# A change to a kernel

A Trainium2 kernel in Tile. Each change is traced through the code before it is run; then its result is given, and at the end why.

## The inputs

From the reference program:

~~~python
kernel_name = 'mk_macaron_d1_jaxref_r8_e16eb8'
_drawn_inputs = setup_inputs
def setup_inputs(seed: int=0):
    np.random.seed(seed)
    _w = jnp.asarray
    def _L0_attn_setup():
        import jax, jax.numpy as jnp
        import numpy as np
        B, S, E, H, G = (2, 256, 256, 16, 4)
        D = E // H
        key = jax.random.key(seed)
        ks = jax.random.split(key, 7)
        scale = 1.0 / np.sqrt(E)
        x = jax.random.normal(ks[0], (B, S, E), dtype=jnp.float32)
        Wq = jax.random.normal(ks[1], (H, E, D), dtype=jnp.float32) * scale
        bq = jax.random.normal(ks[2], (H, D), dtype=jnp.float32) * 0.02
        Wk = jax.random.normal(ks[3], (G, E, D), dtype=jnp.float32) * scale
        bk = jax.random.normal(ks[4], (G, D), dtype=jnp.float32) * 0.02
        Wv = jax.random.normal(ks[5], (G, E, D), dtype=jnp.float32) * scale
        bv = jax.random.normal(ks[6], (G, D), dtype=jnp.float32) * 0.02
        return {'x': x, 'Wq': Wq, 'bq': bq, 'Wk': Wk, 'bk': bk, 'Wv': Wv, 'bv': bv}
    _L0_attn_in = _L0_attn_setup()
    def _L0_ffn_setup():
        import jax, jax.numpy as jnp
        import numpy as np
        D_MODEL = 256
        D_EXPERT = 1024
        EPS = 1e-08
        def ternary_quant(w):
            scale = jnp.mean(jnp.abs(w)) + EPS
            q = jnp.clip(jnp.round(w / scale), -1.0, 1.0) * scale
            return w + jax.lax.stop_gradient(q - w)
        key = jax.random.key(seed)
        k_x, k_up, k_gate, k_down = jax.random.split(key, 4)
        std_in = 1.0 / np.sqrt(D_MODEL)
        std_exp = 1.0 / np.sqrt(D_EXPERT)
        return {'x': jax.random.normal(k_x, (4, 256, D_MODEL), dtype=jnp.float32), 'W_up': jax.random.normal(k_up, (D_EXPERT, D_MODEL), dtype=jnp.float32) * std_in, 'W_gate': jax.random.normal(k_gate, (D_EXPERT, D_MODEL), dtype=jnp.float32) * std_in, 'W_down': jax.random.normal(k_down, (D_MODEL, D_EXPERT), dtype=jnp.float32) * std_exp}
    _L0_ffn_in = _L0_ffn_setup()
    _d = {'L0_attn_x': _L0_attn_in['x'], 'L0_attn_Wq': _L0_attn_in['Wq'], 'L0_attn_bq': _L0_attn_in['bq'], 'L0_attn_Wk': _L0_attn_in['Wk'], 'L0_attn_bk': _L0_attn_in['bk'], 'L0_attn_Wv': _L0_attn_in['Wv'], 'L0_attn_bv': _L0_attn_in['bv'], 'L0_ffn_W_up': _L0_ffn_in['W_up'], 'L0_ffn_W_gate': _L0_ffn_in['W_gate'], 'L0_ffn_W_down': _L0_ffn_in['W_down']}
    _x0 = _d['L0_attn_x']
    _d['L0_attn_x'] = jax.random.normal(jax.random.fold_in(jax.random.key(seed), 1), (16, 256, 256), dtype=_x0.dtype)
    del _x0
    return _d
def setup_inputs(seed=0):
    import zlib
    import numpy as np
    out = dict(_drawn_inputs(seed))
    spreads = {}
    factors = {'L0_attn_bq': 8.0, 'L0_attn_bk': 8.0}
    for name, (base, spread) in spreads.items():
        noise = np.random.default_rng([zlib.crc32(name.encode()), seed]).standard_normal(out[name].shape)
        drawn = base * np.exp(spread * noise) if base else spread * noise
        out[name] = jnp.asarray(drawn.astype(out[name].dtype))
    for name, factor in factors.items():
        out[name] = (out[name] * factor).astype(out[name].dtype)
    return out
~~~

## The kernel

This version passes the check below.

~~~python
from contextlib import ExitStack
import concourse.bass as bass
import concourse.tile as tile
from concourse import mybir
from concourse.masks import make_identity
from concourse._compat import with_exitstack
F32 = mybir.dt.float32
F16 = mybir.dt.float16
BF16 = mybir.dt.bfloat16
I32 = mybir.dt.int32
AF = mybir.ActivationFunctionType
ALU = mybir.AluOpType
AX = mybir.AxisListType
PSUM = bass.MemoryType.PSUM
DRAM = bass.MemoryType.DRAM
P = 128
LN_EPS = 1e-5
TERNARY_EPS = 1e-8
MASK = 61440.0
QTOP = 2.0**12
MROW = 2.0**15
WTOP = 2.0**14
AHEAD = 6
SILU = 4
LAG_NORM = 7.0
DOWN_AT = 3
DOWN_GAP = 2
LAG_DOWN = 3.0
NACT = 2
NCUT = 4
PINF1 = 1
TDA = 0
PINA = 0
PINM = 1
NWARM = 17
NWARM2 = 3
NACT0 = 2
EARLY_F = 3
EARLY_A = 2
LAG_LOAD0 = 12.0
LAG_ROWS0 = 5.0
HP_PARTS = 1000
HP_CAUSAL = 0
HP_NORM = 0
HP_FFN = 0
TD = 2
TDS = 1
DS = 1
C_QUERIES = 14
C_SPLIT = 13
C_TOP = 9
C_MOST = 5
LAG_NORM0 = 10.0
DOWN_AT0 = 5
DOWN_GAP0 = 1
QKV_LEAD = 11
LAG_ANORM = 6.0
LAG_LOAD = 12.0
GAP_PEAK = 1.0
PEAKS = 2
LAG_PARTS = 1.5
LAG_ROWS = 4.0
G1 = 1
G2 = 1
G3 = 1
GAP_EXP = 1.0
LAG_MAX = 5.0
LAG_PROB = 3.0
PACE = 1.2
PACE_START = 10.0
NORM = 1024.0
HALF = NORM / 2
@with_exitstack
def macaron_kernel(
    ctx: ExitStack,
    tc: tile.TileContext,
    x: bass.AP,
    w_upT: bass.AP,
    w_gateT: bass.AP,
    w_downT: bass.AP,
    w_qkv: bass.AP,
    b_qkv: bass.AP,
    out: bass.AP,
):
    nc = tc.nc
    B, S, E = x.shape
    F = w_upT.shape[1]
    G, D = 4, 16
    H = E // D
    EC, FC = E // P, F // P
    TT = 512 // P
    NSB = B * S // 512
    NP = 4
    KP = NP * D
    KR = KP + 32
    U = S // 4
    PLAIN, EVEN, ODD = range(3)
    scale = 1.0 / D**0.5
    assert S == 2 * P and H * D == E
    box = {"in_order": False}
    class Engine:
        def __init__(self, engine):
            self.engine = engine
        def __getattr__(self, name):
            fn = getattr(self.engine, name)
            if not callable(fn):
                return fn
            def issue(*args, **kwargs):
                ins = fn(*args, **kwargs)
                if box["in_order"]:
                    tc.keep_in_program_order(ins)
                return ins
            return issue
    vector, scalar, gpsimd, tensor = (Engine(e) for e in (nc.vector, nc.scalar, nc.gpsimd, nc.tensor))
    x_t = x.rearrange("(n s) (t p) e -> n p (s t) e", s=2, t=2)
    out_t = out.rearrange("(n s) (t p) e -> n p (s t) e", s=2, t=2)
    const = ctx.enter_context(tc.tile_pool(name="const", bufs=1))
    small = ctx.enter_context(tc.tile_pool(name="small", bufs=4))
    psum = ctx.enter_context(tc.tile_pool(name="psum", bufs=8, space=PSUM))
    def bank(shape, name, dtype=F32):
        t = psum.tile([P, 2048 // mybir.dt.size(dtype)], dtype, tag="ps", name=name)
        n = 1
        for d in shape[1:]:
            n *= d
        v = t[: shape[0], :n]
        if len(shape) == 3:
            v = v.rearrange("p (a b) -> p a b", a=shape[1])
        elif len(shape) == 4:
            v = v.rearrange("p (a b c) -> p a b c", a=shape[1], b=shape[2])
        return v
    xs = [const.tile([P, TT, E], F32, tag=f"x{n}", name=f"x{n}") for n in range(NSB)]
    tu = const.tile([P, EC, F], F16, tag="tu", name="tu")
    tg = const.tile([P, EC, F], F16, tag="tg", name="tg")
    td = const.tile([P, FC, E], F16, tag="td", name="td")
    bqkv = const.tile([P, 3], F32, tag="bqkv", name="bqkv")
    wparts = const.tile([P, 2, EC, 3 * P], F16, tag="wparts", name="wparts")
    unscale = const.tile([P, 3], F32, tag="unscale", name="unscale")
    exp_scale = const.tile([P, 1], F32, tag="exp_scale", name="exp_scale")
    fp = ctx.enter_context(tc.tile_pool(name="fp", bufs=3))
    ap_ = ctx.enter_context(tc.tile_pool(name="ap", bufs=2))
    NBUF = 3
    NVAL = 3
    raw = [const.tile([P, H * S // 2], F32, tag=f"Qs{i}", name=f"Qs{i}") for i in range(NBUF)]
    wu = raw[0].rearrange("p (c f) -> p c f", c=EC)
    wg = raw[1].rearrange("p (c f) -> p c f", c=EC)
    wd = raw[2].rearrange("p (c e) -> p c e", c=FC)
    QS = [r.bitcast(F16).rearrange("p (t h q) -> p t h q", t=2, h=H) for r in raw]
    wqkv = ap_.tile([P, 3, 512], F32, tag="pT", name="wqkv", bufs=3)[:, :EC, : 3 * P]
    def load_x(n):
        nc.sync.dma_start(xs[n], x_t[n])
    for s in range(2):
        nc.sync.dma_start(xs[0][:, 2 * s : 2 * s + 2], x_t[0][:, 2 * s : 2 * s + 2])
    for w, w_t in ((wu, w_upT), (wg, w_gateT)):
        for i in range(NCUT):
            cut = slice(i * F // NCUT, (i + 1) * F // NCUT)
            nc.sync.dma_start(w[:, :, cut], w_t.rearrange("(c p) f -> p c f", p=P)[:, :, cut])
    load_x(1)
    nc.sync.dma_start(wd, w_downT.rearrange("(c p) e -> p c e", p=P))
    def load_rest():
        nc.sync.dma_start(wqkv, w_qkv.rearrange("(c p) f -> p c f", p=P))
        nc.sync.dma_start(bqkv, b_qkv)
        for n in range(2, NSB):
            load_x(n)
    ident = const.tile([P, P], F32, tag="ident", name="ident")
    make_identity(nc, ident)
    identh = const.tile([P, P], F16, tag="identh", name="identh")
    ones = const.tile([P, P], F32, tag="ones", name="ones")
    vector.memset(ones, 1.0)
    neg_half = const.tile([P, TT], F32, tag="neg_half", name="neg_half")
    vector.memset(neg_half, -0.5)
    def warm(n, name):
        if n:
            pw = bank([P, P], f"warm_{name}")
            for _ in range(n):
                tensor.matmul(pw, ones, ones, start=True, stop=True)
    def pin(yes, ins):
        if yes:
            tc.keep_in_program_order(ins)
    lnp = ctx.enter_context(tc.tile_pool(name="lnp", bufs=2))
    hp = ctx.enter_context(tc.tile_pool(name="hp", bufs=2))
    dram = ctx.enter_context(tc.tile_pool(name="dram", bufs=2, space=DRAM))
    Ks = [const.tile([KR + 3, G, 3, S], F16, tag=f"ks{i}", name=f"ks{i}") for i in range(NBUF)]
    VT = [const.tile([P, TT, G, 32], F32, tag=f"vt{i}", name=f"vt{i}") for i in range(NVAL)]
    def constant_rows():
        c = ap_.tile([P, 2, 1536], F16, tag="pT", name="constant_rows", bufs=3)
        k, v = c[:, 0, : 3 * S], c[:, 1, :P]
        gpsimd.memset(k[KP:KR], 0.0)
        ku = k[KP:KR].rearrange("p (v u k) -> p v u k", v=3, k=U)
        for which, base in ((EVEN, 0), (ODD, 32)):
            gpsimd.affine_select(
                out=ku[:, which], in_=ku[:, which], pattern=[[0, S // U], [-1, U]],
                compare_op=ALU.is_ge, fill=-MASK, base=base, channel_multiplier=1,
            )
        gpsimd.memset(k[KR : KR + 3], -MROW)
        gpsimd.memset(v[KP:KR], 0.0)
        vj = v[KP:KR].rearrange("p (j b) -> p j b", b=4)
        gpsimd.affine_select(
            out=vj, in_=vj, pattern=[[1, 32], [0, 4]], compare_op=ALU.not_equal,
            fill=MASK, base=0, channel_multiplier=-1,
        )
        box["keys"], box["queries"] = k, v
    def constant_keys():
        for to in Ks:
            nc.sync.dma_start(
                to[KP : KR + 3].rearrange("p g v k -> p g (v k)"),
                box["keys"][KP : KR + 3].unsqueeze(1).to_broadcast([KR + 3 - KP, G, 3 * S]),
            )
    def constant_values():
        for v in VT:
            gpsimd.memset(v, 0.0)
            gpsimd.memset(v[:, :, :, D : D + 1], 1.0)
    def constant_queries():
        for to in QS:
            nc.sync.dma_start(
                to[KP:KR].rearrange("p t h q -> p (t h) q"),
                box["queries"][KP:KR].unsqueeze(1).to_broadcast([32, 2 * H, P]),
            )
    def total(acc, part, first, last):
        tensor.matmul(acc, ones, part, start=first, stop=last)
    def affine(name, acc, factor, eps):
        to = const.tile([P, 1], F32, tag=name, name=name)
        vector.tensor_scalar(to, acc, factor / (E * F), eps, ALU.mult, ALU.add)
        return to
    def half_sign(engine, to, w):
        engine.tensor_scalar(to, w, 0.0, 0.5, ALU.is_ge, ALU.subtract)
    def ternary(t, size, cut, sign):
        vector.scalar_tensor_tensor(t, size, cut, sign, ALU.is_gt, ALU.mult)
    def norm_stages(n, name, factor, finish, early=False):
        xn = lnp.tile([P, TT, E], F32, tag="xn", name=f"xn_{name}", bufs=1)
        mv = small.tile([P, TT, nc.vector.BN_AGGR_DIM], F32, tag="mv", name=f"mv_{name}")
        rstd = small.tile([P, TT], F32, tag="rstd", name=f"rstd_{name}")
        def stats():
            st = small.tile([P, TT, nc.vector.BN_STATS_DIM], F32, tag="st", name=f"st_{name}")
            for t in range(TT):
                pin(PINA if name[0] == "a" else PINF1 if name in ("f0_1", "f0_2") else 0, vector.bn_stats(st[:, t, :], xs[n][:, t, :]))
            for t in range(TT):
                vector.bn_aggr(mv[:, t, :], st[:, t, :])
            ve = small.tile([P, TT], F32, tag="ve", name=f"ve_{name}")
            vector.tensor_scalar(
                ve, mv[:, :, 1], LN_EPS, 1.0 / (factor * factor), ALU.add, ALU.mult
            )
            gpsimd.tensor_tensor(rstd, ve, neg_half, ALU.pow)
        def normalize():
            on_scalar = NACT0 if early else NACT
            shift = small.tile([P, TT], F32, tag="shift", name=f"shift_{name}")
            vector.scalar_tensor_tensor(shift, mv[:, :, 0], -1.0, rstd, ALU.mult, ALU.mult)
            for t in range(TT):
                if t < on_scalar:
                    scalar.activation(
                        xn[:, t, :], xs[n][:, t, :], AF.Identity,
                        bias=shift[:, t : t + 1], scale=rstd[:, t : t + 1],
                    )
                else:
                    vector.tensor_scalar(
                        xn[:, t, :], xs[n][:, t, :], mv[:, t, 0:1], rstd[:, t : t + 1],
                        ALU.subtract, ALU.mult,
                    )
        return [stats, normalize] + [lambda f=f: f(xn) for f in finish]
    def ffn_norm(n, name, tag="xT", early=False):
        parts = lnp.tile([P, 2, EC, TT, P], F16, tag="xparts", name=f"xparts_{name}")
        xT = lnp.tile([P, 2 * EC * TT, P], F16, tag=tag, name=f"xT_{name}", bufs=2 if tag == "xT" else 1)
        def high(xn):
            scalar.copy(parts[:, 0].rearrange("p c t e -> p t c e"), xn.rearrange("p t (c e) -> p t c e", c=EC))
        def low(xn):
            gpsimd.tensor_tensor(
                parts[:, 1].rearrange("p c t e -> p t c e"),
                xn.rearrange("p t (c e) -> p t c e", c=EC),
                parts[:, 0].rearrange("p c t e -> p t c e"), ALU.subtract,
            )
            nc.sync.dma_start(xT, parts.rearrange("p a c t e -> p (a c t e)"), transpose=True)
        view = xT.rearrange("p (a c t) q -> p a c (t q)", a=2, c=EC)
        return view, norm_stages(n, name, NORM, [high, low], early)
    class EarlyNorm:
        def __init__(self, n, name):
            self.n, self.name = n, name
            xT = lnp.tile([P, 2 * EC * TT, P], F16, tag="xT", name=f"xT_{name}")
            self.view = xT.rearrange("p (a c t) q -> p a c (t q)", a=2, c=EC)
            self.xn = lnp.tile([P, TT, E], F32, tag="xn", name=f"xn_{name}", bufs=1)
            self.mv = small.tile([P, TT, nc.vector.BN_AGGR_DIM], F32, tag="mv", name=f"mv_{name}")
            self.rstd = small.tile([P, TT], F32, tag="rstd", name=f"rstd_{name}")
            self.st = small.tile([P, TT, nc.vector.BN_STATS_DIM], F32, tag="st", name=f"st_{name}")
            self.ve = small.tile([P, TT], F32, tag="ve", name=f"ve_{name}")
            self.banks = {}
        def stats(self, tokens):
            for t in tokens:
                vector.bn_stats(self.st[:, t, :], xs[self.n][:, t, :])
        def scales(self, lo, hi):
            for t in range(lo, hi):
                vector.bn_aggr(self.mv[:, t, :], self.st[:, t, :])
            vector.tensor_scalar(
                self.ve[:, lo:hi], self.mv[:, lo:hi, 1], LN_EPS, 1.0 / (NORM * NORM), ALU.add, ALU.mult
            )
            gpsimd.tensor_tensor(self.rstd[:, lo:hi], self.ve[:, lo:hi], neg_half[:, lo:hi], ALU.pow)
        def shift(self, lo, hi):
            self.by = small.tile([P, TT], F32, tag="shift", name=f"shift_{self.name}")
            vector.scalar_tensor_tensor(
                self.by[:, lo:hi], self.mv[:, lo:hi, 0], -1.0, self.rstd[:, lo:hi], ALU.mult, ALU.mult
            )
        def by_vector(self, t):
            vector.tensor_scalar(
                self.xn[:, t, :], xs[self.n][:, t, :], self.mv[:, t, 0:1], self.rstd[:, t : t + 1],
                ALU.subtract, ALU.mult,
            )
        def by_scalar(self, t):
            scalar.activation(
                self.xn[:, t, :], xs[self.n][:, t, :], AF.Identity,
                bias=self.by[:, t : t + 1], scale=self.rstd[:, t : t + 1],
            )
        def transpose(self, c, tokens):
            if c not in self.banks:
                self.banks[c] = bank([P, TT, P], f"xt_{self.name}_{c}")
            for t in tokens:
                tensor.transpose(self.banks[c][:, t, :], self.xn[:, t, c * P : (c + 1) * P], ident)
        def high(self, c):
            scalar.copy(self.view[:, 0, c, :], self.banks[c].rearrange("p t q -> p (t q)"))
        def low(self, c):
            vector.tensor_tensor(
                self.view[:, 1, c, :], self.banks[c].rearrange("p t q -> p (t q)"),
                self.view[:, 0, c, :], ALU.subtract,
            )
    waiting = []
    def later(k, fn):
        waiting.append([k, fn])
    def urgent(yes, fn):
        if not yes:
            return fn
        def wrapped(*args):
            with tc.high_priority(yes):
                fn(*args)
        return wrapped
    def tick():
        nonlocal waiting
        due = []
        keep = []
        for w in waiting:
            w[0] -= 1
            (due if w[0] <= 0 else keep).append(w)
        waiting = keep
        for w in due:
            w[1]()
    def stagger(stages, gaps=None):
        at = 0
        for i, s in enumerate(stages):
            if i == 0:
                s()
            else:
                at += gaps[i - 1] if gaps else 1
                later(at, s)
    scales = {}
    ffn_ready = {}
    def ffn_prepare(key):
        n, p = key
        view, stages = ffn_norm(n, f"f{p}_{n}", early=p == 0 and n < EARLY_F)
        ffn_ready[key] = view
        return stages
    hidden = {}
    def products(key, f, w, acc):
        for c in range(EC):
            for a in range(2):
                tensor.matmul(
                    acc, w[:, c, f * P : (f + 1) * P], ffn_ready[key][:, a, c, :],
                    start=(c == 0 and a == 0), stop=(c == EC - 1 and a == 1),
                )
    class Unit:
        def __init__(self, key, f):
            self.key, self.f = key, f
            self.name = f"{key[1]}_{key[0]}_{f}"
            if f == 0:
                hidden[key] = hp.tile([P, FC, 2, 512], F16, tag="hT", name=f"hT_{key[1]}_{key[0]}")
            self.hT = hidden[key]
        def up(self):
            self.u = bank([P, 512], f"u_{self.name}")
            products(self.key, self.f, tu, self.u)
        def gate(self):
            self.g = bank([P, 512], f"g_{self.name}")
            products(self.key, self.f, tg, self.g)
        def curve(self):
            self.th = fp.tile([P, 512], F32, tag="th", name=f"th_{self.name}")
            if self.key in order[:SILU]:
                scalar.activation(self.th, self.u, AF.Silu, scale=scales["one_u"])
            else:
                scalar.activation(self.th, self.u, AF.Tanh, scale=scales["half_u"])
        def join(self):
            self.h = fp.tile([P, 512], F32, tag="h", name=f"h_{self.name}")
            if self.key in order[:SILU]:
                vector.scalar_tensor_tensor(self.h, self.g, scales["per_u"], self.th, ALU.mult, ALU.mult)
            else:
                tmp = fp.tile([P, 512], F32, tag="tmp", name=f"tmp_{self.name}")
                vector.scalar_tensor_tensor(tmp, self.th, 1.0, self.u, ALU.add, ALU.mult)
                vector.scalar_tensor_tensor(
                    self.h, self.g, 0.25 / (HALF * HALF), tmp, ALU.mult, ALU.mult
                )
        def high(self):
            scalar.copy(self.hT[:, self.f, 0, :], self.h)
        def low(self):
            gpsimd.tensor_tensor(self.hT[:, self.f, 1, :], self.h, self.hT[:, self.f, 0, :], ALU.subtract)
    def ffn_unit(key, f):
        unit = Unit(key, f)
        unit.up()
        unit.gate()
        unit.curve()
        unit.join()
        def split():
            unit.high()
            unit.low()
        later(1, urgent(HP_FFN, split))
    def ffn_down(key, t):
        n, p = key
        hT = hidden[key]
        acc = bank([P, E], f"d_{p}_{n}_{t}")
        for f in range(FC):
            for a in range(2):
                tensor.matmul(
                    acc, hT[:, f, a, t * P : (t + 1) * P], td[:, f, :],
                    start=(f == 0 and a == 0), stop=(f == FC - 1 and a == 1),
                )
        xt = xs[n][:, t, :]
        vector.scalar_tensor_tensor(xt, acc, scales["out"], xt, ALU.mult, ALU.add)
        if p == 1:
            nc.sync.dma_start(out_t[n][:, t, :], xt)
    made = {}
    def attention_prepare(n):
        view, stages = ffn_norm(n, f"a_{n}", "xTa", n < EARLY_A)
        made[n] = {"xT": view}
        return stages
    def project(n, j):
        xT = made[n]["xT"]
        ps = bank([P, 512], f"qkv_{n}_{j}")
        terms = [(a, b, c) for a, b in ((0, 0), (0, 1), (1, 0)) for c in range(EC)]
        for i, (a, b, c) in enumerate(terms):
            tensor.matmul(
                ps, wparts[:, a, c, j * P : (j + 1) * P], xT[:, b, c, :],
                start=(i == 0), stop=(i == len(terms) - 1),
            )
        rows = P if j < 2 else G * D
        full = ap_.tile([P, 512], F32, tag="full", name=f"full_{n}_{j}")
        sp = ap_.tile([P, 2, 512], F16, tag="sp", name=f"sp_{n}_{j}")
        if j < 2:
            to = full.rearrange("p (t j b) -> p t j b", t=TT, b=4)
            src = ps.rearrange("p (t b j) -> p t j b", t=TT, b=4)
        else:
            to, src = full, ps
        scalar.activation(
            to, src, AF.Identity, bias=bqkv[:, j : j + 1], scale=unscale[:, j : j + 1]
        )
        if j == 2:
            made[n]["full"] = full
            dr = dram.tile([KP, G, 512], F16, tag="kd", name=f"kd_{n}")
            made[n]["kd"] = dr
        else:
            dr = dram.tile([KP, H // 2, 512], F16, tag=f"qd{j}", name=f"qd{j}_{n}")
            made[n][f"qd{j}"] = dr
        high = sp[:, 0].rearrange("p (t j b) -> p t j b", t=TT, b=4) if j < 2 else sp[:, 0]
        vector.tensor_scalar(
            high[:rows], src[:rows], unscale[:rows, j : j + 1], bqkv[:rows, j : j + 1], ALU.mult, ALU.add
        )
        def last():
            gpsimd.tensor_tensor(sp[:rows, 1, :], full[:rows], sp[:rows, 0, :], ALU.subtract)
            v = dr.rearrange("(r d) h t -> (d h) r t", r=NP)
            src = sp[:rows]
            if j < 2:
                nc.sync.dma_start(v[:, 0:2], src)
                nc.sync.dma_start(v[:, 2:4], src)
            else:
                for r in range(2):
                    nc.sync.dma_start(
                        v[:, 2 * r : 2 * r + 2], src[:, r : r + 1, :].to_broadcast([rows, 2, 512])
                    )
        later(1, last)
    def values(n):
        vT = made[n]["full"]
        pv = bank([P, TT, G, D], f"v_{n}")
        for t in range(TT):
            tensor.transpose(
                pv[:, t].rearrange("p g d -> p (g d)"),
                vT[G * D :, t * P : (t + 1) * P], ident[G * D :, G * D :],
            )
        vector.tensor_copy(VT[n % NVAL][:, :, :, 0:D], pv)
    def load(q):
        n, s = divmod(q, 2)
        Qs, k = QS[q % NBUF], Ks[q % NBUF][0:KP]
        made[n][s] = Qs
        for j in range(2):
            for t in range(2):
                nc.sync.dma_start(
                    Qs[0:KP, t, j * H // 2 : (j + 1) * H // 2, :],
                    made[n][f"qd{j}"][:, :, s * S + t * P : s * S + (t + 1) * P],
                )
        src = made[n]["kd"][:, :, s * S : (s + 1) * S]
        for which in range(3):
            nc.sync.dma_start(k[:, :, which, :], src)
    peaks = {}
    def peak(q, u):
        n, s = divmod(q, 2)
        Qs = made[n][s].rearrange("p t h (j b) -> p t (h j) b", b=4)
        if u == 0:
            peaks[q] = small.tile([P, 10, 8], F32, tag="tops", name=f"tops_{q}", bufs=2)
        sc = bank([P, 8, U], f"s_{q}_{u}")
        k = Ks[q % NBUF][0:KR]
        def scores(at, g, b):
            c, odd = divmod(b, 2)
            for which, first, n in ((PLAIN, 0, c), (ODD if odd else EVEN, c, 1)):
                if n:
                    tensor.matmul(
                        sc[:, at : at + n, :], Qs[0:KR, b // 4, g * P : (g + 1) * P, b % 4],
                        k[:, g, which, first * U : (first + n) * U], start=True, stop=True,
                    )
                at += n
        if u < 8:
            g, odd = divmod(u, 2)
            scores(0, g, 6 + odd)
            scores(4, g, 4 + odd)
            scores(7, g, odd)
        else:
            for i in range(4):
                scores(2 * i, 2 * (u - 8) + i // 2, 2 + i % 2)
        vector.tensor_reduce(peaks[q][:, u, :], sc, AX.X, ALU.max)
    def peak_parts(q):
        tops = peaks.pop(q)
        pm = bank([P, 2, G * 8], f"peak_{q}")
        pk = pm[:, 0].rearrange("p (t g b) -> p t g b", t=2, g=G)
        each = tops[:, 0:8, :].rearrange("p (g e) k -> p g e k", g=G)
        pairs = tops[:, 8:10, :].rearrange("p a (g e k) -> p (a g) e k", g=2, e=2)
        vector.tensor_reduce(pk[:, 1, :, 2:4], each[:, :, :, 0:4], AX.X, ALU.max)
        vector.tensor_reduce(pk[:, 1, :, 0:2], each[:, :, :, 4:7], AX.X, ALU.max)
        vector.tensor_reduce(pk[:, 0, :, 2:4], pairs, AX.X, ALU.max)
        vector.tensor_reduce(pk[:, 0, :, 0:2], each[:, :, :, 7:8], AX.X, ALU.max)
        r = pm[:, 1]
        parts4 = small.tile([P, 3, 2 * G, 4], F16, tag="pparts", name=f"pparts_{q}")
        parts = parts4.rearrange("p a c b -> p a (c b)")
        p2 = pm[:, 0]
        vector.tensor_scalar(parts[:, 0], p2, 1.0 / MROW, None, ALU.mult)
        vector.scalar_tensor_tensor(r, p2, 1.0 / MROW, parts[:, 0], ALU.mult, ALU.subtract)
        vector.tensor_copy(parts[:, 1], r)
        vector.tensor_tensor(parts[:, 2], r, parts[:, 1], ALU.subtract)
        peaks[q] = parts4
    def peak_rows(q):
        n, s = divmod(q, 2)
        parts = peaks.pop(q)
        pt = bank([6 * G, 4, P], f"pt_{q}", F16)
        for b in range(4):
            tensor.transpose(pt[:, b, :], parts[:, :, :, b].rearrange("p a c -> p (a c)"), identh)
        rows = small.tile([6 * G, 4 * P], F16, tag="prows", name=f"prows_{q}", bufs=1)
        scalar.copy(rows.rearrange("c (p b) -> c p b", b=4), pt.rearrange("c b p -> c p b"))
        scalar.dma_start(
            made[n][s][KR : KR + 3].rearrange("a t (g h) q -> a (t g) (h q)", g=G), rows
        )
    probs = {}
    def exponents(q, g):
        n, s = divmod(q, 2)
        Qs, ks = made[n][s], Ks[q % NBUF]
        pT = ap_.tile([P, 3, 512], F32, tag="pT", name=f"pT_{q}_{g}", bufs=3)
        probs[q, g] = pT
        every = slice(0, KR + 3)
        for u in range(3):
            sc = bank([P, 512], f"st_{q}_{g}_{u}")
            if u < 2:
                keys, mov = ks[every, g, PLAIN, 0:P], Qs[every, u, 4 * g : 4 * g + 4, :]
            else:
                keys, mov = ks[every, g, PLAIN, P:], Qs[every, 1, 4 * g : 4 * g + 4, :]
            tensor.matmul(sc, keys, mov, start=True, stop=True)
            scalar.activation(
                pT[:, u, :].rearrange("p (h b j) -> p h b j", h=4, b=4),
                sc.rearrange("p (h j b) -> p h b j", h=4, b=4), AF.Exp, scale=exp_scale,
            )
        def causal():
            for u in (0, 2):
                v = pT[:, u, :].rearrange("p (h t) -> p h t", h=4)
                gpsimd.affine_select(
                    out=v, in_=v, pattern=[[0, 4], [1, P]], compare_op=ALU.is_ge,
                    fill=0.0, base=0, channel_multiplier=-1,
                )
        later(1, urgent(HP_CAUSAL, causal))
    sums = {}
    def weighted(q, gp):
        n, s = divmod(q, 2)
        v = VT[n % NVAL]
        groups = (2 * gp, 2 * gp + 1)
        pT = [probs.pop((q, g)) for g in groups]
        o = [bank([P, S], f"o_{q}_{g}") for g in groups]
        first = True
        for half in range(2):
            for i2, g in enumerate(groups):
                for i in range(4):
                    at = o[i2][32 * i : 32 * i + 32]
                    moving = pT[i2][:, 2 * half : 2, i * P : (i + 1) * P] if half == 0 else pT[i2][:, 2, i * P : (i + 1) * P]
                    pin(not first, tensor.matmul(
                        at[:, half * P :], v[:, 2 * s + half, g, :], moving,
                        start=half == 0, stop=half == 1, tile_position=(0, 32 * i),
                    ))
                    first = False
        for i2, g in enumerate(groups):
            oT = ap_.tile([P, S], F32, tag="oT", name=f"oT_{q}_{g}", bufs=3)
            scalar.copy(oT, o[i2])
            sums[q, g] = oT
    def attended(q, gp):
        n, s = divmod(q, 2)
        ot = bank([P, 2, 2 * P], f"ot_{q}_{gp}").rearrange("p b (h d) -> p b h d", d=32)
        for gg in range(2):
            oT = sums.pop((q, 2 * gp + gg))
            for b in range(2):
                tensor.transpose(
                    ot[:, b, 4 * gg : 4 * gg + 4, :].rearrange("p h d -> p (h d)"),
                    oT[:, b * P : (b + 1) * P], ident,
                )
        rs = small.tile([P, 2, 8, 1], F32, tag="rs", name=f"rs_{q}_{gp}")
        vector.reciprocal(rs, ot[:, :, :, D : D + 1])
        att = ap_.tile([P, 2, 8, D], F32, tag="att", name=f"att_{q}_{gp}")
        vector.tensor_tensor(att, ot[:, :, :, 0:D], rs.to_broadcast([P, 2, 8, D]), ALU.mult)
        xt = xs[n][:, 2 * s : 2 * s + 2, gp * P : (gp + 1) * P]
        def residual():
            gpsimd.tensor_tensor(xt, xt, att.rearrange("p b h d -> p b (h d)"), ALU.add)
        later(1, residual)
    issued = {}
    clock = 0.0
    class Step:
        def __init__(self, cost, fn, name=None, after=()):
            self.cost, self.fn, self.name, self.after = cost, fn, name, after
        def possible(self):
            return all(e in issued for e, _ in self.after)
        def early(self):
            return max([issued[e] + lag - clock for e, lag in self.after], default=0.0)
    def issue(step):
        nonlocal clock
        step.fn()
        clock += step.cost
        if step.name is not None:
            issued[step.name] = clock
        tick()
    order = [(n, 0) for n in range(AHEAD)]
    for n in range(NSB):
        order.append((n, 1))
        if n + AHEAD < NSB:
            order.append((n + AHEAD, 0))
    def ffn_chain():
        steps = []
        for i, key in enumerate(order):
            if i == 0:
                continue
            mine = [
                Step(1.73, lambda key=key, f=f: ffn_unit(key, f), ("unit", key, f),
                     [(("norm", key), LAG_NORM)] if f == 0 else [])
                for f in range(FC)
            ]
            steps += mine
        for i, key in enumerate(order):
            n, p = key
            at = 8 * i + 4 * i
            for t in range(TT):
                down_at, down_gap = (DOWN_AT, DOWN_GAP) if i else (DOWN_AT0, DOWN_GAP0)
                steps.insert(
                    min(at + (down_at + down_gap * t if i + 1 < len(order) else t), len(steps)),
                    Step(1.75, lambda t=t, k=key: ffn_down(k, t), ("down", n, p, t),
                         [(("unit", key, FC - 1), LAG_DOWN)]),
                )
        return steps
    def prepares():
        steps = []
        for i, key in enumerate(order[1:]):
            if i == 0:
                continue
            n, p = key
            def go(key=key, i=i):
                stages = [urgent(HP_NORM, x) for x in ffn_prepare(key)]
                stagger(stages + [lambda: issued.setdefault(("norm", key), clock)], [G1, G2, G3, 1])
            need = [(("unit", order[i], 1), 0.0)]
            if p == 1:
                need.append((("attended", 2 * n + 1, 1), 0.5))
            steps.append(Step(0.0, go, None, need))
        return steps
    def qkv_chain():
        steps = []
        for n in range(NSB):
            def norm(n=n):
                stages = attention_prepare(n)
                stagger(stages + [lambda: issued.setdefault(("anorm", n), clock)], [G1, G2, G3, 1])
            need = [(("down", n, 0, TT - 1), 1.0)]
            if n > 1:
                need.append((("load", 2 * n - 3), 0.0))
            if n >= NVAL:
                need.append((("weighted", 2 * (n - NVAL) + 1, 1), 0.0))
            at = 8 * n - QKV_LEAD
            if at >= 0:
                need.append((("exponents", at // 4, at % 4), 0.0))
            steps.append(Step(0.0, norm, None, need))
            for j in (2, 0, 1):
                steps.append(Step(
                    1.3, lambda j=j, n=n: project(n, j), ("project", n, j), [(("anorm", n), LAG_NORM if n else LAG_NORM0)]
                ))
            steps.append(Step(0.2, lambda n=n: values(n), ("values", n), [(("project", n, 2), 2.0)]))
        return steps
    def load_chain():
        steps = []
        for q in range(2 * NSB):
            need = [(("project", q // 2, 1), 3.0)]
            if q >= NBUF:
                need.append((("exponents", q - NBUF, 3), 0.0))
            steps.append(Step(0.0, lambda q=q: load(q), ("load", q), need))
        return steps
    def peak_chain():
        steps = []
        for q in range(2 * NSB):
            for u in range(0, 10, PEAKS):
                need = [(("peak", q, u - PEAKS), GAP_PEAK)] if u else [(("load", q), LAG_LOAD if q else LAG_LOAD0)]
                if q >= 2 and u == 0:
                    need.append((("exponents", q - 2, 3), 0.0))
                def some(q=q, u=u):
                    for i in range(PEAKS):
                        peak(q, u + i)
                steps.append(Step(0.23 * PEAKS, some, ("peak", q, u), need))
            steps.append(Step(
                0.0, lambda q=q: urgent(HP_PARTS, peak_parts)(q), ("parts", q), [(("peak", q, 10 - PEAKS), LAG_PARTS)]
            ))
            steps.append(Step(0.22, lambda q=q: peak_rows(q), ("rows", q), [(("parts", q), LAG_ROWS if q else LAG_ROWS0)]))
        return steps
    def sequence_chain():
        steps = []
        for q in range(2 * NSB):
            e = [
                Step(0.66, lambda q=q, g=g: exponents(q, g), ("exponents", q, g),
                     [(("exponents", q, g - 1), GAP_EXP)] if g else
                     [(("rows", q), LAG_MAX), (("values", q // 2), 0.0)])
                for g in range(4)
            ]
            w = [
                Step(1.64, lambda q=q, gp=gp: weighted(q, gp), ("weighted", q, gp),
                     [(("exponents", q, 2 * gp + 1), LAG_PROB)])
                for gp in range(2)
            ]
            a = [
                Step(0.43, lambda q=q, h=h: attended(q, h), ("attended", q, h),
                     [(("weighted", q, h), 1.2)])
                for h in range(2)
            ]
            steps.append([e[0], e[1], e[2], w[0], e[3], a[0], w[1], a[1]])
        flat = []
        for q, mine in enumerate(steps):
            flat += mine
        for q in range(1, 2 * NSB):
            i = 8 * q
            flat[i - 2 : i + 1] = [flat[i], flat[i - 2], flat[i - 1]]
        return flat
    def run(f, chains):
        done = FC * 1.73
        tf = done + sum(s.cost for s in f) - 40.0
        ta = sum(s.cost for c in chains for s in c)
        df, da = done, 0.0
        while f or any(chains):
            ready = [c for c in chains if c and c[0].possible()]
            due = [c for c in ready if c[0].early() <= 0.0]
            if due and da / ta <= (df - PACE_START) / tf * PACE:
                da += due[0][0].cost
                issue(due[0].pop(0))
            elif f and f[0].possible() and f[0].early() <= 0.0:
                df += f[0].cost
                issue(f.pop(0))
            else:
                if f and f[0].possible():
                    ready.append(f)
                if due:
                    best = due[0]
                elif ready:
                    best = min(ready, key=lambda c: c[0].early())
                else:
                    assert waiting, "no step can be issued"
                    tick()
                    continue
                if best is f:
                    df += best[0].cost
                else:
                    da += best[0].cost
                issue(best.pop(0))
    def cut_w(w, lo, hi):
        return w[:, :, lo * P : hi * P]
    sizes = hp.tile([P, FC, 2, 512], F16, tag="hT", name="sizes").rearrange("p f a t -> p (f a t)").bitcast(F32)
    size_u, size_g = (
        sizes[:, i * EC * F : (i + 1) * EC * F].rearrange("p (c f) -> p c f", c=EC) for i in range(2)
    )
    def signs(name, shape):
        t = lnp.tile([P, 2, EC, TT, P], F16, tag="xparts", name=f"signs_{name}")
        t = t.rearrange("p a c t e -> p (a c t e)")
        return t.rearrange("p (c f) -> p c f", c=shape)
    sign_u, sign_g = signs("u", EC), signs("g", EC)
    part_u = small.tile([P, 5], F32, tag="part", name="part_u")
    part_g = small.tile([P, 4], F32, tag="part", name="part_g")
    def sum_by_scalar(size, w, part, i, lo, hi):
        scalar.activation(cut_w(size, lo, hi), cut_w(w, lo, hi), AF.Abs, accum_out=part[:, i : i + 1])
    def sum_by_vector(w, part, i, lo, hi):
        vector.tensor_reduce(
            part[:, i : i + 1], cut_w(w, lo, hi), AX.XY, ALU.add, apply_absolute_value=True
        )
    def u_sign(engine, lo, hi):
        half_sign(engine, cut_w(sign_u, lo, hi), cut_w(wu, lo, hi))
    def g_sign(engine, lo, hi):
        half_sign(engine, cut_w(sign_g, lo, hi), cut_w(wg, lo, hi))
    def u_ternary(lo, hi):
        ternary(cut_w(tu, lo, hi), cut_w(size_u, lo, hi), cuts["u"], cut_w(sign_u, lo, hi))
    def g_ternary(lo, hi):
        ternary(cut_w(tg, lo, hi), cut_w(size_g, lo, hi), cuts["g"], cut_w(sign_g, lo, hi))
    cuts = {}
    box["in_order"] = True
    one = small.tile([P, 1], F32, tag="one", name="one", bufs=1)
    vector.memset(one, 0.0)
    scalar.activation(one, one, AF.Silu)
    constant_values()
    constant_rows()
    warm(NWARM, "start")
    first = EarlyNorm(0, "first")
    ffn_ready[order[0]] = first.view
    for half in range(2):
        first.stats((2 * half, 2 * half + 1))
        first.scales(2 * half, 2 * half + 2)
    for i in range(3):
        sum_by_scalar(size_u, wu, part_u, i, 2 * i, 2 * i + 2)
    sum_by_scalar(size_u, wu, part_u, 3, 6, 7)
    first.by_vector(0)
    first.by_vector(1)
    u_sign(vector, 0, 1)
    sum_by_vector(wu, part_u, 4, 7, 8)
    first.by_vector(2)
    first.by_vector(3)
    u_sign(gpsimd, 1, 2)
    g_sign(gpsimd, 0, 2)
    u_sign(gpsimd, 2, 4)
    g_sign(gpsimd, 2, 4)
    all_u = bank([P, 1], "all_u")
    for i in range(3):
        total(all_u, part_u[:, i : i + 1], i == 0, False)
    for c in range(EC):
        first.transpose(c, (0, 1))
    for i in range(3, 5):
        total(all_u, part_u[:, i : i + 1], False, i == 4)
    for c in range(EC):
        first.transpose(c, (2, 3))
    cuts["u"] = affine("cut_u", all_u, 0.5, 0.5 * TERNARY_EPS)
    u_ternary(0, 1)
    u_ternary(1, 2)
    for c in range(EC):
        first.high(c)
        first.low(c)
    units = {}
    units[0], units[1] = Unit(order[0], 0), Unit(order[0], 1)
    pair = [bank([P, 512], f"u_first_{f}") for f in range(2)]
    for c in range(EC):
        for a in range(2):
            for f in range(2):
                tensor.matmul(
                    pair[f], tu[:, c, f * P : (f + 1) * P], first.view[:, a, c, :],
                    start=(c == 0 and a == 0), stop=(c == EC - 1 and a == 1),
                )
    for f in range(2):
        units[f].u = pair[f]
    for i in range(2):
        sum_by_scalar(size_g, wg, part_g, i, 2 * i, 2 * i + 2)
    for i in range(2, 4):
        sum_by_vector(wg, part_g, i, 2 * i, 2 * i + 2)
    all_g = bank([P, 1], "all_g")
    for i in range(4):
        total(all_g, part_g[:, i : i + 1], i == 0, i == 3)
    scales["one_u"] = affine("one_u", all_u, 1.0 / HALF, TERNARY_EPS / HALF)
    units[0].curve()
    units[1].curve()
    per_u = affine("per_u", all_u, 2.0 * HALF, 2.0 * HALF * TERNARY_EPS)
    vector.reciprocal(per_u, per_u)
    scales["per_u"] = per_u
    scales["half_u"] = affine("half_u", all_u, 0.5 / HALF, 0.5 * TERNARY_EPS / HALF)
    out_scale = affine("out_scale", all_u, 2.0, 2.0 * TERNARY_EPS)
    cuts["g"] = affine("cut_g", all_g, 0.5, 0.5 * TERNARY_EPS)
    g_ternary(0, 1)
    g_ternary(1, 2)
    s_g = affine("s_g", all_g, 1.0, TERNARY_EPS)
    warm(NWARM2, "second")
    units[0].gate()
    units[1].gate()
    u_ternary(2, 4)
    second = EarlyNorm(1, "second")
    ffn_ready[order[1]] = second.view
    def size_by_scalar(size, w, lo, hi):
        scalar.activation(cut_w(size, lo, hi), cut_w(w, lo, hi), AF.Abs)
    def next_up(f):
        units[f] = Unit(order[0], f)
        units[f].up()
        units[f].curve()
    def split(f):
        units[f].high()
        units[f].low()
    units[0].join()
    size_by_scalar(size_g, wg, 4, 6)
    split(0)
    u_sign(gpsimd, 4, 6)
    next_up(2)
    g_ternary(2, 4)
    next_up(3)
    units[1].join()
    split(1)
    g_sign(gpsimd, 4, 6)
    units[2].gate()
    u_ternary(4, 6)
    units[3].gate()
    second.stats((0, 1))
    next_up(4)
    units[2].join()
    size_by_scalar(size_g, wg, 6, 8)
    size_by_scalar(size_u, wu, 7, 8)
    split(2)
    u_sign(gpsimd, 6, 8)
    second.stats((2, 3))
    second.scales(0, 4)
    g_ternary(4, 6)
    next_up(5)
    units[3].join()
    split(3)
    g_sign(gpsimd, 6, 8)
    units[4].gate()
    u_ternary(6, 8)
    units[4].join()
    split(4)
    next_up(6)
    units[5].gate()
    second.shift(0, 2)
    second.by_scalar(0)
    second.by_vector(2)
    second.by_scalar(1)
    second.by_vector(3)
    g_ternary(6, 8)
    units[5].join()
    split(5)
    next_up(7)
    for c in range(EC):
        second.transpose(c, range(TT))
    units[6].gate()
    second.high(0)
    second.low(0)
    units[6].join()
    second.high(1)
    second.low(1)
    split(6)
    units[7].gate()
    units[7].join()
    split(7)
    vector.tensor_copy(identh, ident)
    box["in_order"] = False
    vector.tensor_tensor(out_scale, out_scale, s_g, ALU.mult)
    for f in range(FC):
        issued["unit", order[0], f] = 0.0
    issued["norm", order[0]] = issued["norm", order[1]] = -99.0
    def ternary_down_sums():
        part = small.tile([P, 2], F32, tag="part", name="part_d")
        sign = signs("d", FC)
        for i in range(4):
            rows = slice(2 * i, 2 * i + 2)
            half_sign(gpsimd, sign[:, rows], wd[:, rows])
        for i in range(2):
            rows = slice(4 * i, 4 * i + 4)
            scalar.activation(wd[:, rows], wd[:, rows], AF.Abs, accum_out=part[:, i : i + 1])
        box["part_d"], box["sign_d"] = part, sign
    def ternary_down_scale():
        all_d = bank([P, 1], "all_d")
        for i in range(2):
            total(all_d, box["part_d"][:, i : i + 1], i == 0, i == 1)
        cuts["d"] = affine("cut_d", all_d, 0.5, 0.5 * TERNARY_EPS)
        s_d = affine("s_d", all_d, 1.0, TERNARY_EPS)
        vector.tensor_tensor(out_scale, out_scale, s_d, ALU.mult)
        scales["out"] = out_scale
    def ternary_down(i):
        rows = slice(2 * i, 2 * i + 2)
        ternary(td[:, rows], wd[:, rows], cuts["d"], box["sign_d"][:, rows])
    columns = ((0, E), (E, E + G * D), (E + G * D, E + 2 * G * D))
    def projections_most():
        most = small.tile([P, 5], F32, tag="most", name="most")
        gpsimd.memset(most[:, 4:5], 0.0)
        for i, (lo, hi) in enumerate(columns):
            ins = vector.tensor_reduce(
                most[:, i : i + 1], wqkv[:, :, lo:hi], AX.XY, ALU.max, apply_absolute_value=True
            )
            pin(PINM, ins)
        pin(PINM, vector.tensor_reduce(
            most[:, 3:4], bqkv[:, 0:2], AX.X, ALU.max, apply_absolute_value=True
        ))
        pin(PINM, vector.tensor_reduce(
            most[: G * D, 4:5], bqkv[: G * D, 2:3], AX.X, ALU.max, apply_absolute_value=True
        ))
        box["most"] = most
    def projections_top():
        mt = bank([5, P], "mt")
        tensor.transpose(mt, box["most"], ident)
        top = small.tile([5, 1], F32, tag="top", name="top")
        vector.tensor_reduce(top, mt, AX.X, ALU.max)
        diag = small.tile([5, 5], F32, tag="diag", name="diag")
        vector.tensor_scalar(diag, ident[0:5, 0:5], top, None, ALU.mult)
        box["diag"] = diag
    def projections_split():
        every = bank([P, 5], "every")
        tensor.matmul(every, ones[0:5, :], box["diag"], start=True, stop=True)
        power = small.tile([P, 5], F32, tag="power", name="power")
        vector.tensor_scalar(power[:, 0:3], every[:, 0:3], 2.0**-100, None, ALU.max)
        vector.tensor_copy(power[:, 3:5], every[:, 3:5])
        vector.scalar_tensor_tensor(
            power[:, 3:5], power[:, 0:2], float(E), power[:, 3:5], ALU.mult, ALU.add
        )
        vector.tensor_scalar(power[:, 3:5], power[:, 3:5], 2.0**-40, None, ALU.max)
        bits = small.tile([P, 5], I32, tag="bits", name="bits")
        gpsimd.memset(bits, 0x7F800000)
        vector.tensor_tensor(power.bitcast(I32), power.bitcast(I32), bits, ALU.bitwise_and)
        up = small.tile([P, 5], F32, tag="up", name="up")
        vector.reciprocal(up, power)
        vector.tensor_scalar(up[:, 0:3], up[:, 0:3], WTOP, None, ALU.mult)
        vector.tensor_scalar(up[:, 3:5], up[:, 3:5], QTOP, None, ALU.mult)
        for i, (lo, hi) in enumerate(columns):
            w = wqkv[:, :, lo:hi]
            scalar.activation(w, w, AF.Identity, scale=up[:, i : i + 1])
        vector.tensor_copy(wparts[:, 0], wqkv)
        gpsimd.tensor_tensor(wparts[:, 1], wqkv, wparts[:, 0], ALU.subtract)
        down = 1.0 / (WTOP * NORM)
        keys, values = slice(0, G * D), slice(G * D, 2 * G * D)
        for j in range(2):
            vector.scalar_tensor_tensor(
                unscale[:, j : j + 1], power[:, 0:1], down, up[:, 3:4], ALU.mult, ALU.mult
            )
        vector.scalar_tensor_tensor(
            unscale[keys, 2:3], power[keys, 1:2], down, up[keys, 4:5], ALU.mult, ALU.mult
        )
        vector.tensor_scalar(unscale[values, 2:3], power[values, 2:3], down, None, ALU.mult)
        vector.tensor_scalar(bqkv[:, 0:2], bqkv[:, 0:2], up[:, 3:4], None, ALU.mult)
        vector.tensor_scalar(bqkv[keys, 2:3], bqkv[keys, 2:3], up[keys, 4:5], None, ALU.mult)
        vector.scalar_tensor_tensor(
            exp_scale, power[:, 3:4], scale / (QTOP * QTOP), power[:, 4:5], ALU.mult, ALU.mult
        )
    load_rest()
    constant_keys()
    f = ffn_chain()
    for at, fn in (
        (C_QUERIES, constant_queries), (C_SPLIT, projections_split), (C_TOP, projections_top), (C_MOST, projections_most),
        (TD + 3 * DS, lambda: ternary_down(3)), (TD + 2 * DS, lambda: ternary_down(2)), (TD + DS, lambda: ternary_down(1)),
        (TD, lambda: ternary_down(0)), (TDS, ternary_down_scale), (TDA, ternary_down_sums),
    ):
        f.insert(at, Step(0.0, fn))
    run(f, [prepares(), load_chain(), sequence_chain(), peak_chain(), qkv_chain()])
    while waiting:
        tick()
def kernel(
    L0_attn_x, L0_attn_Wq, L0_attn_bq, L0_attn_Wk, L0_attn_bk, L0_attn_Wv, L0_attn_bv,
    L0_ffn_W_up, L0_ffn_W_gate, L0_ffn_W_down,
):
    import numpy as np
    import concourse.bacc as bacc
    from concourse.bass_utils import run_bass_kernel_spmd
    x, wq, bq, wk, bk, wv, bv, w_up, w_gate, w_down = (
        np.asarray(a)
        for a in (
            L0_attn_x, L0_attn_Wq, L0_attn_bq, L0_attn_Wk, L0_attn_bk, L0_attn_Wv, L0_attn_bv,
            L0_ffn_W_up, L0_ffn_W_gate, L0_ffn_W_down,
        )
    )
    H, E, D = wq.shape
    G = wk.shape[0]
    q = wq.reshape(2, H // 2, E, D).transpose(2, 0, 3, 1)
    k = wk.transpose(1, 2, 0)
    v = wv.transpose(1, 0, 2)
    w_qkv = np.concatenate([q.reshape(E, -1), k.reshape(E, -1), v.reshape(E, -1)], axis=1)
    b_q = bq.reshape(2, H // 2, D).transpose(0, 2, 1)
    b_qkv = np.concatenate([b_q.reshape(-1), bk.T.reshape(-1), bv.reshape(-1)]).reshape(3, -1).T
    given = {
        "x": x, "w_upT": w_up.T, "w_gateT": w_gate.T, "w_downT": w_down.T,
        "w_qkv": w_qkv, "b_qkv": b_qkv,
    }
    nc = bacc.Bacc("TRN2", target_bir_lowering=False, num_devices=1)
    arrays, args = {}, []
    for name, a in given.items():
        a = np.ascontiguousarray(a)
        arrays[f"in_{name}"] = a
        args.append(
            nc.dram_tensor(f"in_{name}", a.shape, mybir.dt.from_np(a.dtype), kind="ExternalInput").ap()
        )
    args.append(nc.dram_tensor("out_0", x.shape, F32, kind="ExternalOutput").ap())
    with tile.TileContext(nc, schedule_with_timeline_sim=True) as tc:
        macaron_kernel(tc, *args)
    r = run_bass_kernel_spmd(nc, [arrays], core_ids=[0])
    return r.results[0]["out_0"]
~~~

## The check

Each version is built for the chip and then run in the instruction-level simulator with its race detector on. The run must end, and the outputs must be finite and agree with the reference within bounds. A version can fail by a data race, a semaphore race, a deadlock, NaN or inf, wrong values, a read of memory that it has not written, or a refusal by the build. The simulator fills memory that was never written with NaN and refuses most reads of bytes that still belong to an earlier tile. Tile gives a tile its slot at its first write; tiles of one tag take their slots in the order in which the code first writes them, while other ready work may be reordered; a deadlock over slots is found when the kernel is built.

## Change 1, to the kernel above

~~~diff
--- before.py
+++ after.py
@@ -28,7 +28,7 @@
 LAG_DOWN = 3.0
 NACT = 2
 NCUT = 4
-PINF1 = 1
+PINF1 = 0
 TDA = 0
 PINA = 0
 PINM = 1
@@ -657,7 +657,7 @@
     def prepares():
         steps = []
         for i, key in enumerate(order[1:]):
-            if i == 0:
+            if i < 2:
                 continue
             n, p = key
             def go(key=key, i=i):
@@ -938,12 +938,18 @@
     units[7].gate()
     units[7].join()
     split(7)
+    load_rest()
+    constant_keys()
+    third = ffn_prepare(order[2])
+    third[0]()
     vector.tensor_copy(identh, ident)
     box["in_order"] = False
+    for stage in third[1:]:
+        stage()
     vector.tensor_tensor(out_scale, out_scale, s_g, ALU.mult)
     for f in range(FC):
         issued["unit", order[0], f] = 0.0
-    issued["norm", order[0]] = issued["norm", order[1]] = -99.0
+    issued["norm", order[0]] = issued["norm", order[1]] = issued["norm", order[2]] = -99.0
     def ternary_down_sums():
         part = small.tile([P, 2], F32, tag="part", name="part_d")
         sign = signs("d", FC)
@@ -1026,8 +1032,6 @@
         vector.scalar_tensor_tensor(
             exp_scale, power[:, 3:4], scale / (QTOP * QTOP), power[:, 4:5], ALU.mult, ALU.mult
         )
-    load_rest()
-    constant_keys()
     f = ffn_chain()
     for at, fn in (
         (C_QUERIES, constant_queries), (C_SPLIT, projections_split), (C_TOP, projections_top), (C_MOST, projections_most),
~~~

### Trace

1. Hunks in order.
 - `PINF1 = 0`: the `pin` on `bn_stats` for "f0_1" and "f0_2" becomes inert.
 - `prepares()`: `i < 2` now also skips key order[2].
 - Before the `identh` copy: `load_rest()`, `constant_keys()`, `third = ffn_prepare(order[2])` and `third[0]()` are traced with `box["in_order"]` True. The other stages follow after it turns False. Tags touched: xparts, xT, xn, mv, rstd, st, ve, shift; buffers xs[2..7], wqkv, bqkv, Ks.
 - `issued["norm", order[2]]` is set to -99.
 - The old calls to `load_rest()` and `constant_keys()` go away.

2. Names. NSB = 16·256/512 = 8 and AHEAD = 6, so order[2] = (2, 0). `ffn_prepare` gives name "f0_2" and early = (p == 0 and 2 < 3), so True. It sets `ffn_ready[(2,0)]`, which `products` later reads. The list is stats, normalize, high, low. The last two are `lambda f=f: f(xn)`, callable without arguments, so `stage()` is legal, and all four stages run.

3. Does anything read xs[2] before it is loaded? `load_x(n)` for n = 2..7 is in `load_rest`, traced just ahead of `third[0]()`; the RAW on xs[2] is seen by Tile. `bqkv`, `wqkv` and Ks only move earlier. `box["keys"]` was set by `constant_rows()` near the start of the in-order section. Each moved read has an earlier writer.

4. Tag pT, bufs 3. First writes: constant_rows, then the wqkv DMA, then exponents (0,0). The old order was the same, since no pT tile is written between. Three slots, two in use, so the DMA needs no release and cannot stall xs[2] behind it.

5. Could pinned stats lock up? Vector waits for xs[2], whose DMA depends on no vector work. Then `ve`, then gpsimd `pow`; gpsimd's earlier pinned work, `split(7)`'s `low`, needs `units[7].join()`, which precedes the stats on vector. `identh` follows. The chain is acyclic. st, mv, ve and rstd have 4 buffers and this is the third norm, so no slot is waited for.

6. xn has bufs 1. First writers: first, second, f0_2. second.xn's last readers are the `second.transpose(c, range(TT))` calls, traced earlier. f0_2's `normalize` writes unpinned, after those. Its `shift` is written within `normalize` from mv and rstd of stage 0. A cycle would need f0_2's write ahead of a pinned reader of second.xn; none exists.

7. xT has bufs 2: first, second, f0_2. first.view's last reader is `units[7].gate()`, before `split(7)`; the transposing DMA must wait for it. Fourth is f0_3, prepared after `("unit", order[2], 1)`; it takes second's slot, whose last reader is unit (order[1], 7). The f chain issues all order[1] units before any of order[2]. The slot frees.

8. xparts has bufs 2. Old order: sign_u, sign_g, sign d, f0_2. New: sign_u, sign_g, f0_2, sign d. sign_u and sign_g end at `u_ternary(6, 8)` and `g_ternary(6, 8)`, both traced earlier. f0_2 ends at its DMA, needing nothing of d. sign d ends at `ternary_down(3)`, which needs only part_d, all_d and td. The swap forms no wait cycle.

9. Does the host-side issuer stall? `prepares` head is now key order[3], needing `("unit", order[2], 1)`. Unit (order[2], 0) needs norm order[2] = -99 + 7, already past. So the f chain proceeds through order[2] and unlocks the head. Middle trip: key order[8] needs ("unit", order[7], 1), same form, and, with p == 1, also ("attended", 3, 1); the last, order[13], likewise. `order[i]` indexing is untouched.

10. Interleaving of an attention norm with f0_3: both use gaps of 1, so normalize, high and low stay first-in first-out across xn and xparts. Normalize, high and low are unpinned inside `run`, and with PINA zero those stats are too, so a norm waiting for xn cannot hold the other's readers back.

11. DMA hazards. f0_2's transposing DMA may run beside the Ks and x loads; the Trainium skill warns only about two transposing streams on different queues or remote writes. All `transpose=True` DMAs here issue from sync. `low`'s parts write precedes its DMA by tracked RAW. The in-place `xs[2]` update by `ffn_down` comes after these reads, WAR tracked.

12. Arithmetic is unchanged: same normalization of x before any update, same scales. The weightiest moved access is f0_2's transposed write into first.view's xT slot, which must wait for `units[7].gate()`, traced before it. No fault was found; the forecast is a pass, with small residue for slot scheduling not visible here.

Verdict before the run: it passes the check (chance of passing: 90 in 100).

### Result

The version passed the check. It also gave the right result on a Trainium2 chip.

## Why change 1 passed

A near version read memory that it had not written, or went out of bounds:

~~~text
RuntimeError: Attempt to read data for sbuf tensor x2_66 (id: 8) accessed memory that's uninitialized
~~~

From that version to this one:

~~~diff
--- before.py
+++ after.py
@@ -939,4 +939,6 @@
     units[7].join()
     split(7)
+    load_rest()
+    constant_keys()
     third = ffn_prepare(order[2])
     third[0]()
@@ -1031,6 +1033,4 @@
             exp_scale, power[:, 3:4], scale / (QTOP * QTOP), power[:, 4:5], ALU.mult, ALU.mult
         )
-    load_rest()
-    constant_keys()
     f = ffn_chain()
     for at, fn in (
~~~

The riskiest read is `third[0]()`: its `stats` runs `vector.bn_stats(st[:, t, :], xs[n][:, t, :])` with n = 2. The only write of `xs[2]` before that use is `load_x(2)`, inside `load_rest()`. This change traces `load_rest()` three calls before `third[0]()`, so Tile sees write then read and makes vector wait for the DMA.

The near version left `load_rest()` just before `f = ffn_chain()`, after all of f0_2's stages were traced. Its message names `x2_66`, which is the tile `x2`, so `xs[2]`. It names no instruction; the reader is likely the first `bn_stats` of f0_2. Dependencies come from the order of tracing, so that read had no writer to wait for.

The kernel before the change kept `load_rest()` late safely. There f0_2's `ffn_prepare` ran from `prepares()` inside `run`, after it.

The early loads find their inputs ready: `wqkv` takes one of three pT slots beside `constant_rows`, and `constant_keys()` reads `box["keys"]`, set by `constant_rows()` long before. The deciding rule is in the code's trace order, with Tile's RAW tracking; the near message confirms it.

The trace in hindsight. Step 3 decided it: `load_rest` is traced before `third[0]()`.

Step 9, "the last, order[13]", is false: `order` has 6 + 8 + 2 = 16 keys, so the last is order[15], needing ("unit", order[14], 1). Step 8, "needs only part_d, all_d and td", is false: `ternary` also reads `wd`, `cuts["d"]` and `sign_d`. Step 11, "warns only about", is false: the Trainium skill also lists SBUF-destination collectives. None alters the outcome.

Step 12 ranks the xT slot first, while the near run broke at `xs[2]`. The pass settles the slot doubts of steps 5 to 8 for the build and simulator; the chip run gave the right result too.

To carry over. When a norm or other consumer is hoisted earlier in a Tile kernel, check that the call that loads its input tile is traced before it, since a later-traced load orders nothing for that read.
